# A change to a kernel

A Trainium2 kernel in raw Bass. Each change is traced through the code before it is run; then its result is given, and at the end why.

## The inputs

From the reference program:

~~~python
kernel_name = 'mk_adaln_d2_jaxref_r8_e32f8c'
~~~

The reference program's inputs, by name, type and shape:

~~~text
L0_attn_x: float32 [16, 256, 128]
L0_attn_Wq: float32 [128, 128]
L0_attn_bq: float32 [128]
L0_attn_gq: float32 [128]
L0_attn_betaq: float32 [128]
L0_attn_Wk: float32 [128, 128]
L0_attn_bk: float32 [128]
L0_attn_gk: float32 [128]
L0_attn_betak: float32 [128]
L0_attn_Wv: float32 [128, 128]
L0_attn_bv: float32 [128]
L0_attn_gv: float32 [128]
L0_attn_betav: float32 [128]
L0_attn_Wfq: float32 [128, 128]
L0_attn_bfq: float32 [128]
L0_attn_Wfk: float32 [128, 128]
L0_attn_bfk: float32 [128]
L0_attn_ga: float32 [128]
L0_attn_ba: float32 [128]
L0_attn_W1: float32 [128, 512]
L0_attn_b1: float32 [512]
L0_attn_W2: float32 [512, 128]
L0_attn_b2: float32 [128]
L0_ffn_Wqkv: float32 [6, 128, 3072]
L0_ffn_q_scale: float32 [6, 64]
L0_ffn_k_scale: float32 [6, 64]
L0_ffn_Wo: float32 [6, 1024, 128]
L0_ffn_ln_g: float32 [6, 128]
L0_ffn_ln_b: float32 [6, 128]
L0_ffn_W1: float32 [6, 128, 682]
L0_ffn_b1: float32 [6, 682]
L0_ffn_W2: float32 [6, 341, 128]
L0_ffn_b2: float32 [6, 128]
L0_c: float32 [16, 128]
L0_wmod: float32 [128, 768]
L1_attn_Wq: float32 [128, 1024]
L1_attn_Wkv: float32 [128, 128]
L1_attn_Wout: float32 [1024, 128]
L1_attn_bout: float32 [128]
L1_attn_rel_emb: float32 [32, 16]
L1_ffn_w1: float32 [128, 512]
L1_ffn_b1: float32 [512]
L1_ffn_w2: float32 [512, 128]
L1_ffn_b2: float32 [128]
L1_c: float32 [16, 128]
L1_wmod: float32 [128, 768]
~~~

## The kernel

This version passes the check below. Parts that the changes do not touch are left out, as marked.

~~~python
import concourse.bass as bass
from concourse import mybir
from contextlib import ExitStack
F32 = mybir.dt.float32
BF16 = mybir.dt.bfloat16
F32R = mybir.dt.float32r
ALU = mybir.AluOpType
ACT = mybir.ActivationFunctionType
AX = mybir.AxisListType
D = 128
NB = 16
SEQ = 256
TOK = NB * SEQ
GRP = 512
NGRP = TOK // GRP
SPG = GRP // SEQ
TPG = GRP // D
HEADS = 16
HD = 64
# ... lines 20 to 24 left out
GLU = int(D * 4 * 2 / 3)
GCH = 3
GW = -(-GLU // GCH)
WIN = 32
BLK = 2 * WIN
KEYS = BLK + WIN
# ... lines 31 to 35 left out
def three_passes(nc, out, lhs, rhs, start=True, stop=True):
    nc.tensor.matmul(out, lhs[0], rhs[0], start=start, stop=False)
    nc.tensor.matmul(out, lhs[0], rhs[1], start=False, stop=False)
    return nc.tensor.matmul(out, lhs[1], rhs[0], start=False, stop=stop)
# ... lines 40 to 49 left out
def window_attention(nc, layer, g, w):
    yT, ident, identb, maskb = g.yT, g.ident, g.identb, g.maskb
    HG = HEADS // 2
    PR = HG // 2
    UPS = 4
    UPL = UPS * NB
    with ExitStack() as ctx:
        sb = lambda n, s, d=F32: ctx.enter_context(nc.sbuf_tensor("wa_" + n, s, d))
        ps = lambda n: ctx.enter_context(nc.psum_tensor("wa_" + n, [128, 512], F32))
        s = g.wa_sems
        v_ready = [s.v_ready0, s.v_ready1]
        wqkv = g.lw.wqkv
        scb = g.lw.scb
        wo = sb("wo", [128, HEADS // 2, D])
        ctab = sb("ctab", [128, 2, 2, HD])
        stab = sb("stab", [128, 2, 2, HD])
        xs = sb("xs", [128, SEQ])
        xp = [sb(f"x{n}", [128, SEQ], F32R) for n in ("high", "low")]
        sq = sb("sq", [128, 2 * HG, HD])
        t1 = sb("t1", [128, 2, 2, HG, HD])
        t2 = sb("t2", [128, 2, 2, HG, HD])
        ss = sb("ss", [128, 2, 2 * HG])
# ... lines 72 to 89 stand in the diff
            def was(self, lag):
                return UPS * self.lead + self.k >= lag
            def has(self, lag):
                return self.was(lag) and (not self.tail or self.k < lag)
            def count(self, per, lag, r):
                here = layer * (UPL * per) + (per * (UPS * self.lead + self.k - lag) + r)
                return here if self.loop is None else here + self.loop * (UPS * per)
            def tiles(self, lag, r):
                here = layer * (UPL // 2) + (2 * self.lead + (self.k - lag) // 2 + r)
                return here if self.loop is None else here + self.loop * 2
# ... lines 100 to 102 left out
            def values(self, lag):
                seq, k = divmod(UPS * self.lead + self.k - lag, UPS)
                here = layer * (16 * 5 * NB) + 16 * (5 * seq + (3 if k < 2 else 5))
                return here if self.loop is None else here + self.loop * (16 * 5)
            def par(self, lag):
                return (self.k - lag) % 2
            def tile(self, lag):
                return (self.k - lag) % UPS // 2
            def half(self, lag):
                return (self.k - lag) % 2
        def run(eng, slot):
            for k in range(UPS):
                slot(Slot(k, 0))
            for k in range(UPS):
                slot(Slot(k, 1))
            with eng.Fori(0, NB - 3) as loop:
                for k in range(UPS):
# ... lines 120 to 126 stand in the diff
            def _(sp):
                sp.wait_ge(s.pads, layer * 3 + 1)
                def shift(seq, col):
                    sp.dma_start(xs[0:64, :], yT[0:64, col]).then_inc(s.xs_ready, 16)
                    sp.dma_start(xs[64:128, 1:SEQ], seq).then_inc(s.xs_ready, 16)
                shift(yT[64:128, 0:SEQ - 1], slice(0, SEQ))
                sp.dma_start(wo[:, :, :], w.Wo[bass.ds(layer, 1)].rearrange(
                    "l (j p) n -> (l p) j n", p=128)).then_inc(s.w_o, 16)
                gated_weights_load(sp, layer, g, w)
                sp.wait_ge(s.pads, layer * 3 + 3)
                def slot(u):
                    if not u.has(0):
                        return
                    if u.k == 0 and u.lead < NB - 1:
                        sp.wait_ge(s.split_done, u.splits(u.lead, 2))
                        first = (u.lead + 1) * SEQ
                        if u.loop is None:
                            shift(yT[64:128, first:first + SEQ - 1], slice(first, first + SEQ))
                        else:
                            shift(yT[64:128, bass.ds(u.loop * SEQ + first, SEQ - 1)], bass.ds(u.loop * SEQ + first, SEQ))
                    sp.wait_ge(s.v_out, u.count(1, 0, 1))
                    tile = vt[:, u.par(0)]
                    sp.dma_start(vv[WIN:KEYS, u.k, 0], tile[0:BLK]).then_inc(v_ready[u.par(0)], 16)
# ... lines 150 to 156 stand in the diff
            @block.tensor
            def _(pe):
                def transposes(out, src, n, rows=128):
                    for p in range(n):
                        last = nc.tensor.transpose(out[0:rows, p * 128:(p + 1) * 128], src(p), ident[:, :])
                    return last
                def slot(u):
                    T, hg = u.tile(0), u.half(0)
                    if u.has(0):
# ... lines 166 to 231 stand in the diff
                        pe.wait_ge(s.qk_out, u.count(2, 1, 2))
# ... lines 233 to 239 stand in the diff
                                for c in range(2):
                                    k0 = (2 * t + c) * BLK
                                    last = nc.tensor.matmul(
                                        SC[e][64 * c:64 * c + 64, p * KEYS:(p + 1) * KEYS],
                                        qT[64 * e:64 * e + 64, u.par(1), p, 64 * c:64 * c + 64],
                                        kT[64 * e:64 * e + 64, h1, p, k0:k0 + KEYS],
                                        start=False, stop=True, skip_group_check=True)
                            last.then_inc(s.score_done, 1)
                run(pe, slot)
# ... lines 249 to 264 stand in the diff
                        if u.was(1):
# ... lines 266 to 279 stand in the diff
                            act.wait_ge(s.score_done, u.count(2, 3, 2))
                        k0 = WIN + u.tile(1) * 128
                        nc.scalar.activation(kT[:, u.half(1), :, k0:k0 + 128], TR[0][:, :].rearrange(
                            "p (a b) -> p a b", a=PR), ACT.Copy).then_inc(s.qk_out, 1)
                        act.wait_ge(s.qk_done, u.count(2, 1, 2))
                        nc.scalar.activation(qT[:, u.par(1), :, :], TR[1][:, :].rearrange(
                            "p (a b) -> p a b", a=PR), ACT.Copy).then_inc(s.qk_out, 1)
                    if u.has(0):
# ... lines 288 to 308 stand in the diff
                    dve.wait_ge(s.split_done, first)
                    nc.vector.tensor_tensor(xp[1][:, :], xs[:, :], xp[0][:, :].bitcast(F32),
                                            ALU.subtract).then_inc(s.split_done, 1)
                split(layer * (32 * NB) + 32, layer * (2 * NB) + 1)
                for t in range(2):
                    nc.vector.tensor_tensor(ctab[:, t, :, :], g.cbase[:, t, :, :], scb[:, :, :], ALU.mult)
                    nc.vector.tensor_tensor(stab[:, t, :, 0:32], g.sbase[:, t, :, 0:32], scb[:, :, 32:64], ALU.mult)
                    last = nc.vector.tensor_tensor(stab[:, t, :, 32:64], g.sbase[:, t, :, 32:64],
                                                   scb[:, :, 0:32], ALU.mult)
                last.then_inc(s.tables, 1)
                dve.wait_ge(s.tables, layer + 1)
                def slot(u):
                    if u.has(0):
                        b, T = u.par(0), u.tile(0)
                        if u.was(2):
                            dve.wait_ge(s.qk_done, u.count(2, 2, 2))
                        for j in range(2):
                            x = PJ[j][:, :].rearrange("p (h d) -> p h d", h=HG)
                            table = lambda t, c: t[:, T, j, c].unsqueeze(1).broadcast_to((128, HG, c.stop - c.start))
                            one, two = slice(0, 32), slice(32, 64)
                            dve.wait_ge(s.sq_done, u.count(2, 0, j + 1))
                            nc.vector.tensor_tensor(t1[:, b, j], x, table(ctab, slice(0, HD)), ALU.mult)
                            nc.vector.tensor_tensor(t2[:, b, j, :, one], x[:, :, two], table(stab, one), ALU.mult)
                            nc.vector.tensor_tensor(t2[:, b, j, :, two], x[:, :, one], table(stab, two),
                                                    ALU.mult).then_inc(s.rot_done, 1)
                        if u.was(2):
                            dve.wait_ge(s.rn_done, u.count(1, 2, 1))
                        nc.vector.tensor_reduce(ss[:, b, :], sq[:, :, :], AX.X, ALU.add).then_inc(s.sum_done, 1)
# ... lines 337 to 361 stand in the diff
                    if u.has(1):
                        b = u.par(1)
# ... lines 364 to 375 stand in the diff
                def slot(u):
                    if not u.has(0):
                        return
                    b = u.par(0)
                    pool.wait_ge(s.rot_done, u.count(2, 0, 2))
                    nc.gpsimd.tensor_tensor(t1[:, b], t1[:, b], t2[:, b], ALU.add).then_inc(s.radd_done, 1)
                    pool.wait_ge(s.ss_done, u.count(1, 0, 1))
                    if u.was(1):
                        pool.wait_ge(s.qk_ready, u.count(1, 1, 1))
                    nc.gpsimd.tensor_tensor(rn[:, b, :], ss[:, b, :], g.mhalf[:, 0:2 * HG], ALU.pow).then_inc(s.rn_done, 1)
# ... lines 386 to 388 left out
                    nc.gpsimd.tensor_tensor(q, q, rn[:, b, :].unsqueeze(2).broadcast_to((128, 2 * HG, HD)),
                                            ALU.mult).then_inc(s.qk_ready, 1)
                run(pool, slot)
                pool.wait_ge(s.gated_loaded, layer * (16 * GATED_LOADS) + 16 * GATED_LOADS)
                nc.gpsimd.tensor_tensor(g.lw.w1[0][:, :], g.lw.w1_full[:, :], g.zero.broadcast_to((128, 2 * GLU)),
                                        ALU.add).then_inc(s.w1_high, 1)
                pool.wait_ge(s.w1_high, layer + 1)
                nc.gpsimd.tensor_tensor(g.lw.w1[1][:, :], g.lw.w1_full[:, :], g.lw.w1[0][:, :].bitcast(F32),
                                        ALU.subtract)
WA_SEMS = ("v_out", "v_ready0", "v_ready1", "w_o", "gated_loaded", "w1_high", "split_done", "pads", "tables", "xs_ready", "proj_done", "sq_done", "ss_done",
           "sum_done", "rn_done", "rot_done", "radd_done", "qk_ready", "qk_done", "qk_out", "score_done", "mx_done",
           "sub_done", "exp_done", "pT_done", "pT_out", "pv_done", "rs_done", "norm_done", "oT_done", "oT_out",
           "wo_done", "wo_out")
# ... lines 402 to 404 left out
        self.par = at % 2
    def count(self, per, r, lag=0):
        n = self.base + (per * (self.at - lag) + r)
        return n if self.loop is None else n + self.loop * (per * self.step)
    def has(self, lag):
        return self.loop is not None and self.at >= 1 or self.at >= lag
# ... lines 411 to 421 left out
def skewed(eng, order, steps, n=NGRP):
    deepest = max(lag for _, lag in order)
    head = deepest + 2
    pairs = (n - head) // 2
    def turn(t, loop=None):
        for name, lag in order:
# ... lines 428 to 431 left out
    with eng.Fori(0, pairs) as loop:
        turn(head, loop)
        turn(head + 1, loop)
    for t in range(head + 2 * pairs, n + deepest):
        turn(t)
def ring_wait(eng, sem, grp, per, lag=2):
# ... lines 438 to 440 left out
def layernorm_modulate(nc, tag, g, dst, scale, bias, from_dram=None):
    with ExitStack() as ctx:
        sb = lambda n, s, d=F32: ctx.enter_context(nc.sbuf_tensor(tag + n, s, d))
        ps = lambda n: ctx.enter_context(nc.psum_tensor(tag + n, [128, GRP], F32))
# ... lines 445 to 451 left out
        TA = [ps("ta0"), ps("ta1")]
        TB = [ps("tb0"), ps("tb1")]
# ... lines 454 to 457 left out
        with nc.Block() as block:
# ... lines 459 to 488 left out
            def _(dve):
# ... lines 490 to 510 left out
                def norm(u):
                    dve.wait_ge(rstd_done, u.count(1, 1))
                    ring_wait(dve, back_done, u, 1)
                    for t in range(TPG):
                        last = nc.vector.tensor_scalar(xn[:, u.par, t, :], rows(u)[:, t, :], mv[:, u.par, t, 0:1],
                                                       rstd[:, u.par, t:t + 1], ALU.subtract, ALU.mult)
# ... lines 517 to 528 left out
            def _(act):
                def front(u):
                    if from_dram is not None:
                        act.wait_ge(turned, u.count(1, 1))
                        nc.scalar.activation(g.xT[:, u.cols()], TA[u.par][:, :], ACT.Copy).then_inc(x_done, 1)
# ... lines 534 to 542 left out
    sb = lambda n, s, d=F32: ctx.enter_context(nc.sbuf_tensor("lw_" + n, s, d))
# ... lines 544 to 550 left out
def attention_weights_load(sp, layer, g, w, loaded):
# ... lines 552 to 554 left out
    for n, v in enumerate((w.q_scale, w.k_scale)):
        sp.dma_start(lw.scb[:, n, :], v[bass.ds(layer, 1)].broadcast_to((128, HD))).then_inc(loaded, 16)
def gated_weights_load(sp, layer, g, w):
    lw, loaded = g.lw, g.wa_sems.gated_loaded
    sp.dma_start(lw.w1_full[:, :], w.W1[bass.ds(layer, 1)].rearrange("l p n -> (l p) n")).then_inc(loaded, 16)
    for j in range(GCH):
# ... lines 561 to 563 left out
        for a in range(2):
            c0 = a * GLU + j * GW
# ... lines 566 to 586 left out
def gated_mlp(nc, layer, g, w):
    yT, ident = g.yT, g.ident
    with ExitStack() as ctx:
        sb = lambda n, s, d=F32: ctx.enter_context(nc.sbuf_tensor("gm_" + n, s, d))
        ps = lambda n: ctx.enter_context(nc.psum_tensor("gm_" + n, [128, GRP], F32))
# ... lines 592 to 600 left out
        xp = [sb(f"x{n}", [128, GRP], F32R) for n in ("high", "low")]
# ... lines 602 to 620 left out
        with nc.Block() as block:
            @block.sync
            def _(sp):
                sp.wait_ge(s.pads, layer + 1)
# ... lines 625 to 636 left out
            def _(pe):
# ... lines 638 to 652 left out
                def multiply(u, prepare_next):
# ... lines 654 to 663 left out
                    for j in range(GCH):
                        r = glu_rows(j)
                        wait_chunk(pe, s.gelu_done, u, GCH, max(j - 1, 0))
                        three_passes(nc, GT[j % 2][0:r, :], [x[:, GLU + j * GW:GLU + j * GW + r] for x in w1],
                                     [x[:, :] for x in xp]).then_inc(s.gate_done, 1)
                        wait_chunk(pe, s.act_done, u, GCH, max(j - 1, 0))
                        three_passes(nc, AT[j % 2][0:r, :], [x[:, j * GW:j * GW + r] for x in w1],
                                     [x[:, :] for x in xp]).then_inc(s.a_done, 1)
# ... lines 672 to 680 left out
            def _(act):
# ... lines 682 to 691 left out
                def multiply(u, prepare_next):
                    for j in range(GCH):
# ... lines 694 to 696 left out
                        nc.scalar.activation(gl[0:r, j % 2, :], GT[j % 2][0:r, :], ACT.Gelu,
                                             bias=b1[0:r, 1, j:j + 1]).then_inc(s.gelu_done, 1)
# ... lines 699 to 701 left out
            def _(dve):
                nc.vector.memset(fs[:, :], 0.0).then_inc(s.pads, 1)
                rows = TA[:, :].rearrange("p (t f) -> p t f", t=TPG)
                def prepare(u, part):
# ... lines 706 to 725 left out
                    else:
                        dve.wait_ge(s.xn_out, u.n(2, 2))
                        nc.vector.tensor_tensor(xp[1][:, :], xnT[:, :], xp[0][:, :].bitcast(F32),
                                                ALU.subtract).then_inc(s.xn_parts, 1)
                def multiply(u, prepare_next):
                    for j in range(GCH):
# ... lines 732 to 736 left out
                        nc.vector.scalar_tensor_tensor(
                            out=hid[0:r, j % 2, :], in0=AT[j % 2][0:r, :], scalar=b1[0:r, 0, j:j + 1],
                            in1=gl[0:r, j % 2, :], op0=ALU.add, op1=ALU.mult).then_inc(s.act_done, 1)
# ... lines 740 to 772 left out
def linear_attention(nc, g, w):
    yT, ident = g.yT, g.ident
    with ExitStack() as ctx:
        sb = lambda n, s, d=F32: ctx.enter_context(nc.sbuf_tensor("la_" + n, s, d))
        ps = lambda n: ctx.enter_context(nc.psum_tensor("la_" + n, [128, GRP], F32))
# ... lines 778 to 797 left out
        vt = sb("vt", [128, 2, TPG, D + 1])
# ... lines 799 to 802 left out
        mx = sb("mx", [HEADS, SPG])
        nm = sb("nm", [HEADS, SPG])
# ... lines 805 to 823 left out
        def tiles(bank):
            return bank[:, :].rearrange("p (t f) -> p t f", t=TPG)
        with nc.Block() as block:
            @block.sync
            def _(sp):
# ... lines 829 to 832 left out
                for n, v in enumerate((w.bq, w.bk, w.bv, w.gq, w.betaq, w.gk, w.betak, w.bfq, w.bfk, w.ga, w.ba)):
                    sp.dma_start(vec[:, n:n + 1], v.unsqueeze(1)).then_inc(s.loaded, 16)
                for n, v in enumerate((w.gv, w.betav)):
                    sp.dma_start(gvb[:, n, :], v.unsqueeze(0).broadcast_to((128, D))).then_inc(s.loaded, 16)
# ... lines 837 to 840 left out
            def _(pe):
                pe.wait_ge(s.loaded, ALL_LOADED)
                def project(u):
                    ring_wait(pe, s.qk_out, u, SPG + 1, 1)
# ... lines 845 to 863 left out
                def feature(u):
                    pe.wait_ge(s.qk_out, u.count(SPG + 1, SPG + 1))
# ... lines 866 to 915 left out
            def _(act):
                act.wait_ge(s.loaded, ALL_LOADED)
                nc.scalar.activation(pk0[:, :], vec[:, 8:9], ACT.Tanh).then_inc(s.pk0_t, 1)
                def project(u):
                    ring_wait(act, s.rowed, u, 3, 1)
                    for n in range(3):
                        act.wait_ge(s.projected, u.count(3, n + 1))
                        nc.scalar.activation(col[:, n, :], A[n][:, :], ACT.Identity,
                                             bias=vec[:, n:n + 1]).then_inc(s.col_out, 1)
                def to_cols(u):
# ... lines 926 to 928 left out
                    for q in range(SPG):
                        nc.scalar.activation(qk[:, u.par, 0, q * SEQ:(q + 1) * SEQ], A[2][:, q * SEQ:(q + 1) * SEQ],
                                             ACT.Identity, bias=vec[:, 4:5], scale=vec[:, 3:4],
                                             accum_out=qsum[:, u.par, q:q + 1]).then_inc(s.qk_out, 1)
                    act.wait_ge(s.coled, u.count(2, 2))
                    nc.scalar.activation(qk[:, u.par, 1, :], A[3][:, :], ACT.Identity, bias=vec[:, 6:7],
                                         scale=vec[:, 5:6]).then_inc(s.qk_out, 1)
                def feature(u):
                    ring_wait(act, s.num_done, u, 2, 1)
                    for n in range(2):
                        act.wait_ge(s.phi_done, u.count(2, n + 1))
                        nc.scalar.activation(phi[:, n, :], B[n][:, :], ACT.Tanh,
                                             bias=vec[:, 7 + n:8 + n]).then_inc(s.tanh_done, 1)
                    act.wait_ge(s.nm_done, u.count(1, 1))
                    ring_wait(act, s.sct_turned, u, 1, 1)
                    for q in range(SPG):
                        nc.scalar.activation(ex[:, q, :], B[2][0:HEADS, q * SEQ:(q + 1) * SEQ], ACT.Exp,
                                             bias=nm[:, q:q + 1], accum_out=tot[:, q:q + 1])
                    nc.scalar.activation(z0[:, :], nm[:, :], ACT.Exp).then_inc(s.exp_done, 1)
# ... lines 948 to 953 left out
            def _(dve):
                nc.vector.memset(vt[:, :, :, D:D + 1], 1.0).then_inc(s.pads, 1)
# ... lines 956 to 978 left out
                def feature(u):
                    dve.wait_ge(s.qk_out, u.count(SPG + 1, SPG))
# ... lines 981 to 985 left out
                    nc.vector.tensor_reduce(mx[:, :], B[2][0:HEADS, :].rearrange("p (q k) -> p q k", q=SPG), AX.X,
                                            ALU.max).then_inc(s.mx_done, 1)
                    dve.wait_ge(s.mx_done, u.count(1, 1))
                    nc.vector.tensor_scalar(nm[:, :], mx[:, :], 0.0, -1.0, ALU.max, ALU.mult).then_inc(s.nm_done, 1)
                def weigh(u):
                    dve.wait_ge(s.tanh_done, u.count(2, 1))
                    nc.vector.tensor_scalar(phi[:, 0, :], phi[:, 0, :], 1.0, None, ALU.add).then_inc(s.plus1, 1)
                    dve.wait_ge(s.exp_done, u.count(1, 1))
                    nc.vector.tensor_tensor(tot[:, :], tot[:, :], z0[:, :], ALU.add).then_inc(s.tot_done, 1)
                    dve.wait_ge(s.tot_done, u.count(1, 1))
                    nc.vector.reciprocal(rc[:, :], tot[:, :]).then_inc(s.rc_done, 1)
                    dve.wait_ge(s.rc_done, u.count(1, 1))
                    nc.vector.tensor_tensor(s0[:, :], z0[:, :], rc[:, :], ALU.mult).then_inc(s.s0_done, 1)
                    nc.vector.tensor_tensor(ex[:, :, :], ex[:, :, :], rc[:, :].unsqueeze(2).broadcast_to(
                        (HEADS, SPG, SEQ)), ALU.mult).then_inc(s.ex_done, 1)
# ... lines 1001 to 1024 left out
                def divide(u):
                    half = TPG // SPG
# ... lines 1027 to 1033 left out
                    nc.vector.reciprocal(dn[:, :, :], dn[:, :, :]).then_inc(s.rdn_done, 1)
                    dve.wait_ge(s.rdn_done, u.count(1, 1))
                    for q in range(SPG):
                        nc.vector.tensor_tensor(
# ... lines 1038 to 1040 left out
                            ALU.mult).then_inc(s.ao_done, 1)
# ... lines 1042 to 1061 left out
            def _(pool):
                pool.wait_ge(s.loaded, ALL_LOADED)
                pool.wait_ge(s.pads, 1)
# ... lines 1065 to 1069 left out
                def to_cols(u):
                    pool.wait_ge(s.normed, u.count(3, 3))
                    ring_wait(pool, s.kv_done, u, 1)
                    nc.gpsimd.tensor_tensor(vt[:, u.par, :, 0:D], row[:, 2, :, :], gvb[:, 0, :].unsqueeze(1).broadcast_to(
                        (128, TPG, D)), ALU.mult).then_inc(s.vt_scaled, 1)
                    pool.wait_ge(s.vt_scaled, u.count(1, 1))
                    nc.gpsimd.tensor_tensor(vt[:, u.par, :, 0:D], vt[:, u.par, :, 0:D], gvb[:, 1, :].unsqueeze(
                        1).broadcast_to((128, TPG, D)), ALU.add).then_inc(s.vt_ready, 1)
# ... lines 1078 to 1084 left out
def plain_mlp(nc, tag, g, src, w1_d, b1_d, w2_d, b2_d, gate, skip=None, out_d=None):
    xT, ident = g.xT, g.ident
    with ExitStack() as ctx:
        sb = lambda n, s, d=F32: ctx.enter_context(nc.sbuf_tensor(tag + n, s, d))
        ps = lambda n: ctx.enter_context(nc.psum_tensor(tag + n, [128, GRP], F32))
# ... lines 1090 to 1095 left out
        sm = sb("sm", [128, 2, GRP])
# ... lines 1097 to 1105 left out
        with nc.Block() as block:
            @block.sync
            def _(sp):
                sp.dma_start(w1[:, :], w1_d).then_inc(loaded, 16)
                for j in range(MCH):
                    sp.dma_start(b1[:, j:j + 1], b1_d[j * 128:(j + 1) * 128].unsqueeze(1)).then_inc(loaded, 16)
                sp.dma_start(w2[:, :, :], w2_d.rearrange("(j p) n -> p j n", p=128)).then_inc(loaded, 16)
                sp.dma_start(b2[:, :], b2_d.unsqueeze(1)).then_inc(loaded, 16)
# ... lines 1114 to 1151 left out
            def _(act):
                act.wait_ge(loaded, 16 * (3 + MCH))
                def up(u):
                    ring_wait(act, down_done, u, 1)
                    for j in range(MCH):
                        act.wait_ge(up_done, u.count(MCH, j + 1))
                        nc.scalar.activation(hid[:, u.par, j, :], H[j][:, :], ACT.Gelu,
                                             bias=b1[:, j:j + 1]).then_inc(gelu_done, 1)
# ... lines 1160 to 1192 left out
class PairSlot:
    UPS = HEADS // 2
# ... lines 1195 to 1197 left out
        self.lead = NB if tail else 1 if loop is not None else 0
    def has(self, lag):
        u = self.k - lag
        return u >= 0 if self.lead == 0 else u < 0 if self.tail else True
    def was(self, lag):
        return self.lead > 0 or self.k >= lag
    def count(self, per, lag, r):
        here = per * (self.UPS * self.lead + self.k - lag) + r
        return here if self.loop is None else here + self.loop * (self.UPS * per)
# ... lines 1207 to 1217 left out
    def par(self, lag):
        return (self.k - lag) % 2
def multiquery_attention(nc, g, w):
    xT, hT, ident = g.xT, g.yT, g.ident
    SPAN = 384
    with ExitStack() as ctx:
        sb = lambda n, s, d=F32: ctx.enter_context(nc.sbuf_tensor("mq_" + n, s, d))
        ps = lambda n: ctx.enter_context(nc.psum_tensor("mq_" + n, [128, 512], F32))
# ... lines 1226 to 1238 left out
        bias = sb("bias", [128, HEADS, SPAN])
# ... lines 1240 to 1242 left out
        vv = sb("vv", [128, 2, HD + 1])
        pb = sb("pb", [128, 2, 2, SPAN])
        nm = sb("nm", [128, 2, 2, 2])
        pT = sb("pT", [128, 2, 2, SPAN])
        rs = sb("rs", [128, 2, 2])
        on = sb("on", [128, 2, 2, 2, HD])
        oT = sb("oT", [128, 2, SEQ])
        yo = sb("yo", [128, SEQ])
        tick = sb("tick", [128, 2])
        SC = [ps("sc0"), ps("sc1")]
        TR = [ps("tr0"), ps("tr1")]
        PV, PQ, PO, PY = ps("pv"), ps("pq"), ps("po"), ps("py")
# ... lines 1255 to 1267 left out
        with nc.Block() as block:
# ... lines 1269 to 1283 left out
            def _(pe):
# ... lines 1285 to 1295 left out
                def slot(u):
# ... lines 1297 to 1317 left out
                    if u.has(2):
                        for e in range(2):
                            pe.wait_ge(s.exp_done, u.count(2, 2, e + 1))
# ... lines 1321 to 1326 left out
                    if u.has(3):
                        if u.k == 3:
                            pe.wait_ge(s.v_out, u.seqs(1, 3, 1))
                        if u.was(4):
                            pe.wait_ge(s.norm_done, u.count(1, 4, 1))
# ... lines 1332 to 1338 left out
                        last.then_inc(s.pv_done, 1)
# ... lines 1340 to 1352 left out
                    if u.has(4):
                        pe.wait_ge(s.norm_done, u.count(1, 4, 1))
# ... lines 1355 to 1358 left out
                        if u.k in (2, 4) and not u.tail:
                            pe.wait_ge(s.v_out, u.seqs(1, u.k, 1))
# ... lines 1361 to 1373 left out
            def _(act):
                act.wait_ge(s.dist_mm, 1)
                nc.scalar.activation(dist[:, :], PY[0:HEADS, 0:SPAN], ACT.Copy).then_inc(s.dist_out, 1)
                def slot(u):
                    if u.has(0):
# ... lines 1379 to 1383 left out
                        if u.k == 0:
                            if u.was(1):
                                act.wait_ge(s.score_done, u.count(2, 1, 2))
                            nc.scalar.activation(kT[:, :], PQ[:, SEQ:2 * SEQ], ACT.Copy).then_inc(s.k_out, 1)
                    if u.has(1):
                        for e in range(2):
                            for t in range(2):
                                c = slice(0, 128) if t == 0 else slice(128, 384)
                                act.wait_ge(s.max_done, u.count(2, 1, e + 1))
                                last = nc.scalar.activation(pb[:, u.par(1), e, c], pb[:, u.par(1), e, c], ACT.Exp,
                                                            bias=nm[:, u.par(1), e, t:t + 1], scale=-1.0)
                            last.then_inc(s.exp_done, 1)
                    if u.has(2):
                        for e in range(2):
                            act.wait_ge(s.p_turned, u.count(2, 2, e + 1))
                            if u.was(4):
                                act.wait_ge(s.pv_done, u.count(1, 4, 1))
                            nc.scalar.activation(pT[:, u.par(2), e, :], TR[e][:, 0:SPAN], ACT.Copy).then_inc(s.p_out, 1)
                    if u.k == 0 and u.has(0):
                        act.wait_ge(s.vT_done, u.seqs(1, 0, 1))
                        nc.scalar.activation(vT[:, :], PO[:, SEQ:2 * SEQ], ACT.Copy).then_inc(s.vT_out, 1)
                    if u.k == 2 and not u.tail:
                        act.wait_ge(s.v_turned, u.seqs(1, 2, 1))
                        if u.was(3):
                            act.wait_ge(s.pv_done, u.count(1, 3, 1))
                        nc.scalar.activation(vv[:, :, 0:HD], PO[:, SEQ:2 * SEQ].rearrange(
                            "p (t d) -> p t d", t=2)[:, :, 0:HD], ACT.Copy).then_inc(s.v_out, 1)
# ... lines 1411 to 1458 left out
        sb = lambda n, s, d=F32: ctx.enter_context(nc.sbuf_tensor("md_" + n, s, d))
# ... lines 1460 to 1532 left out
        sb = lambda n, s, d=F32: ctx.enter_context(nc.sbuf_tensor(n, s, d))
# ... lines 1534 to 1577 left out
def shape_constants():
# ... lines 1579 to 1585 left out
    half = np.arange(0, HD, 2, dtype=f)
# ... lines 1587 to 1622 left out
~~~

## The check

Each version is built for the chip and then run in the instruction-level simulator with its race detector on. The run must end, and the outputs must be finite and agree with the reference within bounds. A version can fail by a data race, a semaphore race, a deadlock, NaN or inf, wrong values, a read of memory that it has not written, or a refusal by the build. The simulator fills memory that was never written with NaN and refuses most reads of bytes that still belong to an earlier tile.

## Change 1, to the kernel above

~~~diff
--- before.py
+++ after.py
@@ -72,18 +72,18 @@
         rn = sb("rn", [128, 2, 2 * HG])
         qT = sb("qT", [128, 2, PR, 128])
         kT = sb("kT", [128, 2, PR, WIN + SEQ])
-        vt = sb("vt", [128, 2, HG, HD + 1])
-        vv = sb("vv", [128, UPS, 2, HG, HD + 1])
+        vt = sb("vt", [128, 2, HG, HD])
+        vv = sb("vv", [128, UPS, 2, HG, HD])
         pb = sb("pb", [128, 2, 2, PR, KEYS])
         pT = sb("pT", [128, 2, 2, PR, 128])
-        mx = sb("mx", [128, 2, PR])
+        nm = sb("nm", [128, 2, 2, PR])
+        sm = sb("sm", [128, 2, 2, PR])
         rs = sb("rs", [128, 2, PR])
-        on = sb("on", [128, 2, HG, HD])
         oT = sb("oT", [128, 2, HEADS // 2, 128])
         PJ = [ps("pj0"), ps("pj1")]
         TR = [ps("tr0"), ps("tr1")]
         SC = [ps("sc0"), ps("sc1")]
-        PV = [ps("pv0"), ps("pv1")]
+        VB, OB = ps("vb"), ps("ob")
         class Slot:
             def __init__(self, k, lead, loop=None):
                 self.k, self.lead, self.loop, self.tail = k, lead, loop, lead == NB
@@ -120,7 +120,7 @@
                     slot(Slot(k, 2, loop))
             for k in range(UPS):
                 slot(Slot(k, NB - 1))
-            for k in range(5):
+            for k in range(4):
                 slot(Slot(k, NB))
         with nc.Block() as block:
             @block.sync
@@ -150,7 +150,7 @@
                     sp.dma_start(vv[0:KEYS, u.k, 1], tile[BLK - WIN:2 * BLK]).then_inc(v_ready[u.par(0)], 16)
                     if u.tile(0) == 0:
                         if u.was(2):
-                            sp.wait_ge(s.pv_done, u.count(2, 2, 2))
+                            sp.wait_ge(s.pv_done, u.count(1, 2, 1))
                         sp.dma_start(vv[0:WIN, u.k + 2, 0], tile[2 * BLK - WIN:2 * BLK]).then_inc(
                             v_ready[u.par(0)], 16)
                 run(sp, slot)
@@ -166,66 +166,60 @@
                         if u.k == 0:
                             pe.wait_ge(s.split_done, u.splits(u.lead, 2))
                         for j in range(2):
-                            if j == 0 and u.was(1):
-                                pe.wait_ge(s.v_out, u.count(1, 1, 1))
-                            elif u.was(5):
-                                pe.wait_ge(s.oT_out, u.count(1, 5, 1))
-                            elif u.was(1):
-                                pe.wait_ge(s.rot_done, u.count(2, 1, 2))
+                            if u.was(1):
+                                pe.wait_ge(s.rot_done, u.count(2, 1, j + 1))
                             three_passes(nc, PJ[j][:, :], [x[:, T * 128:(T + 1) * 128] for x in xp],
                                          [x[:, j, hg * 512:(hg + 1) * 512] for x in wqkv]).then_inc(s.proj_done, 1)
-                    for e in range(2):
+                    if u.has(3):
+                        pe.wait_ge(s.norm_done, u.count(1, 3, 1))
                         if u.has(2):
-                            pe.wait_ge(s.exp_done, u.count(2, 2, e + 1))
-                            if e == 0:
-                                pe.wait_ge(s.qk_out, u.count(2, 2, 2))
-                            transposes(TR[e], lambda p: pb[:, u.par(2), e, p, :], PR, KEYS).then_inc(s.pT_done, 1)
-                        if u.has(3):
-                            if e == 0:
-                                pe.wait_ge(v_ready[u.par(3)], u.values(3))
-                            pe.wait_ge(s.pT_out, u.count(2, 3, e + 1))
-                            if u.was(4):
-                                pe.wait_ge(s.norm_done, u.count(2, 4, e + 1))
-                            for p in range(PR):
-                                for c in range(2):
-                                    last = nc.tensor.matmul(
-                                        PV[e][64 * c:64 * c + 64, p * (HD + 1):(p + 1) * (HD + 1)],
-                                        pT[0:KEYS, u.par(3), e, p, 64 * c:64 * c + 64],
-                                        vv[0:KEYS, (u.k - 3) % UPS, c, 2 * p + e, :], start=True, stop=True)
-                            last.then_inc(s.pv_done, 1)
+                            pe.wait_ge(s.qk_out, u.count(2, 2, 2))
+                        else:
+                            pe.wait_ge(s.pT_out, u.count(2, 4, 2))
+                        if u.was(5) and u.k % 2 == 0:
+                            pe.wait_ge(s.wo_out, u.tiles(5, 1))
+                        for e in range(2):
+                            transposes(TR[e], lambda p: pb[:, u.par(3), e, p, :], PR, KEYS).then_inc(s.pT_done, 1)
+                    if u.has(4):
+                        pe.wait_ge(v_ready[u.par(4)], u.values(4))
+                        pe.wait_ge(s.pT_out, u.count(2, 4, 2))
+                        if u.was(5):
+                            pe.wait_ge(s.oT_out, u.count(1, 5, 1))
+                        for p in range(PR):
+                            for c in range(2):
+                                for e in range(2):
+                                    q0 = p * 128 + 64 * c
+                                    last = nc.tensor.matmul(OB[64 * e:64 * e + 64, q0:q0 + 64],
+                                                            vv[0:KEYS, (u.k - 4) % UPS, c, 2 * p + e, :],
+                                                            pT[0:KEYS, u.par(4), e, p, 64 * c:64 * c + 64],
+                                                            start=True, stop=True)
+                        last.then_inc(s.pv_done, 1)
                     def turn_rotated(j):
                         transposes(TR[1 - j], lambda p: t1[:, u.par(1), j, 2 * p:2 * p + 2, :].rearrange(
                             "p a b -> p (a b)"), PR).then_inc(s.qk_done, 1)
                     if u.has(1):
                         pe.wait_ge(s.qk_ready, u.count(1, 1, 1))
                         for j in (1, 0):
-                            if u.was(2):
-                                pe.wait_ge(s.pT_out, u.count(2, 2, 2 - j))
+                            if u.was(3):
+                                pe.wait_ge(s.pT_out, u.count(2, 3, 2 - j))
+                            elif u.was(2):
+                                pe.wait_ge(s.qk_out, u.count(2, 2, 2 - j))
                             turn_rotated(j)
                     if u.has(0):
-                        pe.wait_ge(s.rot_done, u.count(2, 0, 1))
-                        three_passes(nc, PJ[0][:, :], [x[:, T * 128:(T + 1) * 128] for x in xp],
+                        if u.was(1):
+                            pe.wait_ge(s.v_out, u.count(1, 1, 1))
+                        three_passes(nc, VB[:, :], [x[:, T * 128:(T + 1) * 128] for x in xp],
                                      [x[:, 2, hg * 512:(hg + 1) * 512] for x in wqkv]).then_inc(s.proj_done, 1)
-                    if u.has(4):
-                        pe.wait_ge(s.norm_done, u.count(2, 4, 2))
-                        if u.has(0):
-                            pe.wait_ge(s.rot_done, u.count(2, 0, 2))
-                        else:
-                            pe.wait_ge(s.oT_out, u.count(1, 5, 1))
-                        transposes(PJ[1], lambda p: on[:, u.par(4), 2 * p:2 * p + 2, :].rearrange(
-                            "p a b -> p (a b)"), PR).then_inc(s.oT_done, 1)
-                    if u.has(5) and u.k % 2 == 0:
-                        pe.wait_ge(s.oT_out, u.count(1, 5, 1))
+                    if u.has(4) and u.k % 2 == 1:
+                        pe.wait_ge(s.oT_out, u.count(1, 4, 1))
                         if u.has(1):
                             pe.wait_ge(s.qk_out, u.count(2, 1, 2))
-                        elif u.has(3):
-                            pe.wait_ge(s.pT_out, u.count(2, 3, 2))
                         else:
-                            pe.wait_ge(s.wo_out, u.tiles(7, 1))
+                            pe.wait_ge(s.pT_out, u.count(2, 3 if u.has(3) else 4, 2))
                         if u.lead == 1:
                             pe.wait_ge(s.w_o, layer * 16 + 16)
                         for j in range(HEADS // 2):
-                            last = nc.tensor.matmul(TR[1][:, 0:128], wo[:, j, :], oT[:, u.tile(5), j, :],
+                            last = nc.tensor.matmul(TR[1][:, 0:128], wo[:, j, :], oT[:, u.tile(4), j, :],
                                                     start=(j == 0), stop=(j == HEADS // 2 - 1))
                         last.then_inc(s.wo_done, 1)
                     if u.has(1):
@@ -233,7 +227,7 @@
                         t, h1 = u.tile(1), u.half(1)
                         for e in range(2):
                             if u.was(2):
-                                pe.wait_ge(s.sub_done, u.count(2, 2, e + 1))
+                                pe.wait_ge(s.exp_done, u.count(2, 2, e + 1))
                             nc.tensor.matmul(SC[e][:, 0:PR * KEYS], identb[:, :], maskb[:, t, :, :],
                                              start=True, stop=False, skip_group_check=True)
                             for p in range(PR):
@@ -249,16 +243,24 @@
             @block.scalar
             def _(act):
                 def slot(u):
-                    def weights(lag, e):
-                        if u.has(lag):
-                            act.wait_ge(s.sub_done, u.count(2, lag, e + 1))
-                            nc.scalar.activation(pb[:, u.par(lag), e, :, :], pb[:, u.par(lag), e, :, :],
-                                                 ACT.Exp).then_inc(s.exp_done, 1)
+                    def weights(lag, e, pairs):
+                        if not u.has(lag):
+                            return
+                        if pairs[0] == 0:
+                            act.wait_ge(s.mx_done, u.count(2, lag, e + 1))
+                            if u.was(lag + 2):
+                                act.wait_ge(s.pT_done, u.count(2, lag + 2, 2))
+                        for p in pairs:
+                            last = nc.scalar.activation(
+                                pb[:, u.par(lag), e, p, :], SC[e][:, p * KEYS:(p + 1) * KEYS], ACT.Exp,
+                                bias=nm[:, u.par(lag), e, p:p + 1], accum_out=sm[:, u.par(lag), e, p:p + 1])
+                        if pairs[-1] == PR - 1:
+                            last.then_inc(s.exp_done, 1)
                     def turned_out(e):
-                        act.wait_ge(s.pT_done, u.count(2, 2, e + 1))
-                        if u.was(4):
-                            act.wait_ge(s.pv_done, u.count(2, 4, 2))
-                        nc.scalar.activation(pT[0:KEYS, u.par(2), e, :, :], TR[e][0:KEYS, :].rearrange(
+                        act.wait_ge(s.pT_done, u.count(2, 3, e + 1))
+                        if u.was(5):
+                            act.wait_ge(s.pv_done, u.count(1, 5, 1))
+                        nc.scalar.activation(pT[0:KEYS, u.par(3), e, :, :], TR[e][0:KEYS, :].rearrange(
                             "p (a b) -> p a b", a=PR), ACT.Copy).then_inc(s.pT_out, 1)
                     def squares(j):
                         act.wait_ge(s.proj_done, u.count(3, 0, j + 1))
@@ -266,14 +268,19 @@
                             act.wait_ge(s.ss_done, u.count(1, 1, 1))
                         nc.scalar.activation(sq[:, j * HG:(j + 1) * HG, :], PJ[j][:, :].rearrange(
                             "p (h d) -> p h d", h=HG), ACT.Square).then_inc(s.sq_done, 1)
+                    weights(2, 1, (0, 1))
                     if u.has(0):
                         squares(0)
-                    weights(2, 1)
-                    if u.has(0):
                         squares(1)
-                    if u.has(2):
+                    weights(2, 1, (2, 3))
+                    if u.has(3):
                         turned_out(0)
                         turned_out(1)
+                    if u.has(4):
+                        act.wait_ge(s.pv_done, u.count(1, 4, 1))
+                        nc.scalar.activation(oT[:, u.tile(4), PR * u.half(4):PR * (u.half(4) + 1), :],
+                                             OB[:, :].rearrange("p (a b) -> p a b", a=PR),
+                                             ACT.Copy).then_inc(s.oT_out, 1)
                     if u.has(1):
                         act.wait_ge(s.qk_done, u.count(2, 1, 1))
                         if u.was(3):
@@ -288,21 +295,15 @@
                         act.wait_ge(s.proj_done, u.count(3, 0, 3))
                         if u.was(2):
                             act.wait_ge(v_ready[u.par(2)], u.values(2))
-                        nc.scalar.activation(vt[:, u.par(0), :, 0:HD], PJ[0][:, :].rearrange(
+                        nc.scalar.activation(vt[:, u.par(0), :, :], VB[:, :].rearrange(
                             "p (h d) -> p h d", h=HG), ACT.Copy).then_inc(s.v_out, 1)
-                    if u.has(4):
-                        act.wait_ge(s.oT_done, u.count(1, 4, 1))
-                        nc.scalar.activation(oT[:, u.tile(4), PR * u.half(4):PR * (u.half(4) + 1), :],
-                                             PJ[1][:, :].rearrange("p (a b) -> p a b", a=PR),
-                                             ACT.Copy).then_inc(s.oT_out, 1)
-                    weights(1, 0)
+                    weights(1, 0, range(PR))
                 run(act, slot)
             @block.vector
             def _(dve):
                 nc.vector.memset(xs[:, 0:1], 0.0).then_inc(s.pads, 1)
                 nc.vector.memset(kT[:, :, :, 0:WIN], 0.0)
-                nc.vector.memset(vv[0:WIN, 0:2, 0, :, :], 0.0)
-                nc.vector.memset(vt[:, :, :, HD:HD + 1], 1.0).then_inc(s.pads, 2)
+                nc.vector.memset(vv[0:WIN, 0:2, 0, :, :], 0.0).then_inc(s.pads, 2)
                 def split(loaded, first):
                     dve.wait_ge(s.xs_ready, loaded)
                     nc.vector.tensor_copy(xp[0][:, :], xs[:, :]).then_inc(s.split_done, 1)
@@ -337,25 +338,21 @@
                         dve.wait_ge(s.sum_done, u.count(1, 0, 1))
                         nc.vector.tensor_scalar(ss[:, b, :], ss[:, b, :], 1e-24, None,
                                                 ALU.max).then_inc(s.ss_done, 1)
-                    if u.has(3):
-                        b = u.par(3)
-                        pv = [PV[e][:, 0:PR * (HD + 1)].rearrange("p (a b) -> p a b", a=PR) for e in range(2)]
-                        for e in range(2):
-                            dve.wait_ge(s.pv_done, u.count(2, 3, e + 1))
-                            nc.vector.reciprocal(rs[:, e, :], pv[e][:, :, HD]).then_inc(s.rs_done, 1)
-                        for e in range(2):
-                            dve.wait_ge(s.rs_done, u.count(2, 3, e + 1))
-                            nc.vector.tensor_tensor(
-                                on[:, b, :, :].rearrange("p (a e) d -> p a e d", e=2)[:, :, e, :],
-                                pv[e][:, :, 0:HD], rs[:, e, :].unsqueeze(2).broadcast_to((128, PR, HD)),
-                                ALU.mult).then_inc(s.norm_done, 1)
+                    if u.has(2):
+                        b = u.par(2)
+                        dve.wait_ge(s.exp_done, u.count(2, 2, 2))
+                        nc.vector.reciprocal(rs[:, :, :], sm[:, b]).then_inc(s.rs_done, 1)
+                        dve.wait_ge(s.rs_done, u.count(1, 2, 1))
+                        weights = pb[:, b].rearrange("p e a k -> p (e a) k")
+                        nc.vector.tensor_tensor(weights, weights, rs[:, :, :].rearrange("p e a -> p (e a)").unsqueeze(2)
+                                                .broadcast_to((128, HG, KEYS)), ALU.mult).then_inc(s.norm_done, 1)
                     if u.k == UPS - 1 and u.lead < NB - 1:
                         dve.wait_ge(s.proj_done, u.count(3, 0, 3))
                         loaded = layer * (32 * NB) + 32 * (u.lead + 2)
                         split(loaded if u.loop is None else loaded + u.loop * 32, u.splits(u.lead + 1, 1))
-                    if u.has(5) and u.k % 2 == 0:
-                        dve.wait_ge(s.wo_done, u.tiles(5, 1))
-                        c0 = (u.lead + (u.k - 5) // UPS) * SEQ + u.tile(5) * 128
+                    if u.has(4) and u.k % 2 == 1:
+                        dve.wait_ge(s.wo_done, u.tiles(4, 1))
+                        c0 = (u.lead + (u.k - 4) // UPS) * SEQ + u.tile(4) * 128
                         col = slice(c0, c0 + 128) if u.loop is None else bass.ds(u.loop * SEQ + c0, 128)
                         nc.vector.tensor_tensor(yT[:, col], TR[1][:, 0:128], yT[:, col],
                                                 ALU.add).then_inc(s.wo_out, 1)
@@ -364,12 +361,7 @@
                         for e in range(2):
                             sc = SC[e][:, 0:PR * KEYS].rearrange("p (a b) -> p a b", a=PR)
                             dve.wait_ge(s.score_done, u.count(2, 1, e + 1))
-                            nc.vector.tensor_reduce(mx[:, e, :], sc, AX.X, ALU.max).then_inc(s.mx_done, 1)
-                            dve.wait_ge(s.mx_done, u.count(2, 1, e + 1))
-                            if u.was(3):
-                                dve.wait_ge(s.pT_done, u.count(2, 3, 2))
-                            nc.vector.tensor_tensor(pb[:, b, e], sc, mx[:, e, :].unsqueeze(2).broadcast_to(
-                                (128, PR, KEYS)), ALU.subtract).then_inc(s.sub_done, 1)
+                            nc.vector.tensor_reduce(nm[:, b, e, :], sc, AX.X, ALU.max, negate=True).then_inc(s.mx_done, 1)
                 run(dve, slot)
             @block.gpsimd
             def _(pool):
~~~

### Trace

1. Hunks in order.
- Buffers: `vt`/`vv` lose the ones column; `mx` and `on` go; `nm` and `sm` arrive as [128,2,2,PR]; PSUM `PV` pair becomes `VB`, `OB`.
- Tail: five slots become four.
- SP: the `pv_done` wait becomes one per unit.
- PE: PJ waits; transposes at lag 3; PV product at lag 4, written transposed into `OB`; V projection in `VB`; `wo` at lag 4 on odd k; SC reuse waits on `exp_done`.
- ACT: Exp straight from SC with bias `nm` and `accum_out` `sm`; `oT` copied from `OB`.
- DVE: vt memset gone; weights normalised in `pb` at lag 2; negated max.

2. Space and bits. PSUM tensors are PJ 2, TR 2, SC 2, VB, OB: 8 banks, as before. SBUF shrinks: `on` and `vv`'s column outweigh `nm` and `sm`. Each `OB` matmul is a complete group with `start=True,stop=True`, so clearing of neighbours' bits loses nothing. Columns p*128+64c+0..63 for p 0..3, on both partition halves, fill all 512 columns, so ACT reads nothing unwritten.

3. Is the transposed product right? lhsT is `vv[0:96, .., 2p+e, :]` (96x64), rhs is `pT[0:96, .., 64c:64c+64]`. The result is [64 d, 64 q] at partitions 64e. So partition = e*64+d and column = p*128+q. `oT` takes it as pair p, and `wo` is loaded `(j p) n -> p j`, row e*64+d of pair j. These agree.

4. Trip counts. 64 units; unit 63 at lag 4 falls in slot 67, tail k=3, and `has(4)` there is k<4. `range(4)` covers it. `wo` runs at odd k: slot 5 gives `tiles(4,1)` = 2+(1-4)//2+1 = 1, tile(4)=(-3)%4//2=0, after units 0 and 1. Column: (1+(-3)//4)*256 = 0. At k=3 tile is 1. In the loop, lead 2 adds loop*SEQ. Slot 67: tiles = 32-1+1 = 32, sequence 15. All consistent.

5. TR banks. In one slot: pT transposes, `turned_out`, `turn_rotated`, kT/qT copies, `wo` in TR[1], DVE read.
- pT at slot n waits `qk_out(2,2,2)`, which is the previous slot's copies, and on even k `wo_out, u.tiles(5,1)`. At k=2 of lead 1 that is 2-2+1 = 1, equal to slot 5's value; at k=0 of lead L it is 2L-2, equal to lead L-1, k=3.
- `turn_rotated` waits `pT_out` with r=1 for j=1 (TR[0]) and r=2 for j=0 (TR[1]); slot 2 uses `qk_out(2,2,..)` of unit 0 instead.
- Tail k=2 lacks has(2) and waits `pT_out(2,4,2)` plus wo_out. Tail k=3's `wo` waits `pT_out` lag 4; the DVE read of slot 65 was already awaited at k=2.

6. `pb`, `nm`, `sm` with two parities.
- Unit n: Exp e=0 at ACT slot n+1 and e=1 at n+2, DVE multiply at n+2, transposes at n+3. Unit n+2's first Exp sits at the end of slot n+3 and waits `pT_done(2,3,2)`, unit n; its e=1 waits lag 4, also unit n.
- `sm`: that pT_done follows `norm_done` of unit n, which follows DVE's `reciprocal` read. Closed.
- `nm`: DVE rewrites the parity in slot n+3, after `dve.wait_ge(s.exp_done, u.count(2,2,2))` passed in slot n+2. Closed.
- `rs`: the multiply waits `rs_done`, now one per unit, count(1,2,1).

7. SC. ACT reads bank e only after `mx_done` for e, so DVE and ACT never share a bank. PE rewrites SC[e] after `exp_done(2,2,e+1)`, which implies the max read too. For e=1 Exp is split around the squares, with the increment on p=3; ACT is strict FIFO, so p=0..2 come before it.

8. `vv` has four unit slots and its reader moved from lag 3 to lag 4. Does SP overwrite `vv[.., u.k]` for unit n+4 before unit n's product? SP waits `v_out` of n+4; ACT's copy waits `proj_done` third of n+4; PE issues `OB` products of unit n earlier in that same slot than `VB`. The Trainium skill's TensorE page says MATMULs start and complete in program order, so the chain holds. The third DMA, into `u.k+2`, waits `pv_done(1,2,1)`, the old occupant n-2.

9. That third wait at SP slot n is now met only in PE slot n+2. Is there a cycle?
- With n at k=0, PE's product of n-2 needs v_ready of n-2 (already issued), pT_out of n-2 and oT_out of n-3, both ACT slot n+1. ACT slot n+1's `v_out` waits v_ready of n-1, a k=3 unit, already issued.
- ACT slot n+2's `v_out` waits unit n's third DMA, but PE's product precedes `VB` and ACT's pT and oT copies precede that wait. It resolves.
- For k=1: SP slot n+1 waits the product in PE slot n+3. That needs norm_done of n and qk_out of n+1, from slot n+2, which finish. It resolves.
- SP's next `shift` is at slot n+4 and its split is at n+7.

10. Can v_ready counts be met by other DMAs? Per parity and sequence there are 3 then 2 transfers. Unit 2's transfers follow `v_out` of unit 2, which waits all 48 of unit 0; unit 4's follow the 80. So each threshold is met only by the intended set.

11. Other cycles. PE's pT wait `norm_done(1,3,1)` comes from DVE slot n-1, which needs Exp e=1 at ACT slot n-1, before any wait on late PE work. DVE's split waits `proj_done` 3; PE reaches it through pT, OB and rotated transposes, needing no DVE work later than slot n-1. `wo` needs `oT_out` and `qk_out` of this slot, both ahead of `weights(1,0)`. No cycle appears.

12. Remaining buffers. `OB` is rewritten after `oT_out(1,5,1)`. `pT` parity is rewritten after `pv_done(1,5,1)`. `oT` tile: unit n+4's copy waits its pv_done, which PE issues after the old `wo`. PJ[j] waits its `rot_done`, and DVE's rotation waited `sq_done`. `VB` waits `v_out` of the previous unit. `pads`: 1, then 2 on the vv memset, total 3 as `pads, layer * 3 + 3` asks; the kT memset is ahead of it on DVE.

13. Operands. ACT reading PSUM with a per-partition bias and `accum_out` has its form elsewhere in the kernel (`ex`, `tot`, rewritten per group without clearing). DVE's multiply has two SBUF inputs from partition 0. `negate=True` on `tensor_reduce` is a keyword that no printed passing line uses, and the Trainium skill does not say; it stays a small residual doubt. Its sign fits `bias=nm`: exp(x - max).

14. Weighing: no fault was found. The riskiest access is SP's overwrite of `vv` with the reader at lag 4, closed by PE issuing `OB` before `VB` and by `pv_done(1,2,1)`. The remainder is the unseen keyword and the long SP stall. The forecast is a pass.

Verdict before the run: it passes the check (chance of passing: 85 in 100).

### Result

The version passed the check.

## Why change 1 passed

A near version deadlocked:

~~~text
DeadlockException: Deadlock detected!
simulate(): machine quiescent with 6 timeline(s) still parked — deadlock:
  Core 0: PE waits for ACT, ACT waits for PE.
  The program has branches, so an instruction said to be still to come may never run.
  Core 0: PE is stuck at I-4627 (RegisterAlu, just before kernel.py:161): wa_qk_out (Sem119) is 128 and must be >= 130. ACT I-4722 (Activation, kernel.py:286) adds 1 on each pass of its loop, and ACT is stuck in that loop at I-5525; 31 more instructions would add to it.
[cut]
~~~

From that version to this one:

~~~diff
--- before.py
+++ after.py
@@ -173,5 +173,8 @@
                     if u.has(3):
                         pe.wait_ge(s.norm_done, u.count(1, 3, 1))
-                        pe.wait_ge(s.qk_out, u.count(2, 2, 2))
+                        if u.has(2):
+                            pe.wait_ge(s.qk_out, u.count(2, 2, 2))
+                        else:
+                            pe.wait_ge(s.pT_out, u.count(2, 4, 2))
                         if u.was(5) and u.k % 2 == 0:
                             pe.wait_ge(s.wo_out, u.tiles(5, 1))
~~~

The easiest place to break was the drain after the last unit. Here `has(lag)` needs `self.k < lag` in the tail, so at tail k=2 lag 3 still exists (unit 63) while lag 2 would be unit 64, which does not exist.

The near version waited there unconditionally: `pe.wait_ge(s.qk_out, u.count(2, 2, 2))`, which is 2*(64+2-2)+2 = 130 in the first layer. 64 units with two increments each give 128. The message prints exactly that: `wa_qk_out (Sem119) is 128 and must be >= 130`, with PE and ACT waiting for each other. ACT likely waits for `pT_done` of unit 63, count 127, which PE would signal after the missed wait; the message does not name that ACT wait.

The version that passed guards the wait with `if u.has(2):`. Otherwise it waits `s.pT_out, u.count(2, 4, 2)`, which is 2*(64+2-4)+2 = 126: both copies of unit 62 out of `TR`, made in the slot before. That is reachable and is the right guard for rewriting `TR[0]` and `TR[1]`. The DVE read of `TR[1]` is covered by `wo_out, u.tiles(5, 1)` = 32-2+1 = 31, the tile of tail k=1.

The rule, from the code, is that a wait may ask only for increments of units that run.

The trace in hindsight. The forecast was right. Step 5 decided it with "Tail k=2 lacks has(2) and waits pT_out(2,4,2) plus wo_out", together with the tail counts of step 4; it did not work out that the other wait would ask for 130 out of 128. Step 14 ranked the `vv` overwrite above this place, but its closing chain in steps 8 and 9 holds on recount. The result settles step 13's open doubt on `negate=True` and step 14's on the SP stall, in the simulator only; a chip run is not run. No verdict rested on a left-out line.

To carry over. When a software-pipelined stage moves to a later lag, recompute in the drain slots each wait it makes on an earlier lag, and check that the unit counted there exists.
